# A change to a kernel

A Trainium2 kernel in raw Bass. Each change is traced through the code before it is run; then its result is given, and at the end why.

## The inputs

The reference program's inputs, by name, type and shape:

~~~text
r_dense_x: float32 [512, 128]
ids: int32 [512, 26]
tbl_0: float32 [1250, 128]
tbl_1: float32 [1000, 128]
tbl_2: float32 [1250, 128]
tbl_3: float32 [125000, 128]
tbl_4: float32 [12500, 128]
tbl_5: float32 [12500, 128]
tbl_6: float32 [12500, 128]
tbl_7: float32 [1250, 128]
tbl_8: float32 [1000, 128]
tbl_9: float32 [1000, 128]
tbl_10: float32 [1000, 128]
tbl_11: float32 [1250, 128]
tbl_12: float32 [12500, 128]
tbl_13: float32 [12500, 128]
tbl_14: float32 [12500, 128]
tbl_15: float32 [12500, 128]
tbl_16: float32 [1250, 128]
tbl_17: float32 [12500, 128]
tbl_18: float32 [1000, 128]
tbl_19: float32 [1000, 128]
tbl_20: float32 [1000, 128]
tbl_21: float32 [1250, 128]
tbl_22: float32 [1000, 128]
tbl_23: float32 [1250, 128]
tbl_24: float32 [1250, 128]
tbl_25: float32 [1000, 128]
W_top1: float32 [479, 512]
b_top1: float32 [512]
W_top2: float32 [512, 256]
b_top2: float32 [256]
W_top3: float32 [256, 1]
~~~

## The kernel

This version passes the check below.

~~~python
from contextlib import ExitStack
import concourse.bass as bass
from concourse import mybir
F32 = mybir.dt.float32
I32 = mybir.dt.int32
U32 = mybir.dt.uint32
F32R = mybir.dt.float32r
HIGH_BITS = 0xFFFFF000
ALU = mybir.AluOpType
ACT = mybir.ActivationFunctionType
P = 128
BATCH = 512
TILES = BATCH // P
FEATURES = 26
DIM = 128
SLOTS = FEATURES + 1
N1, N2 = 512, 256
C1, C2 = N1 // P, N2 // P
ONEHOT = [1, 8, 9, 10, 18, 19]
ROWS = 1000
RP = 125
RC = ROWS // RP
K = len(ONEHOT)
GATHERED = [f for f in range(FEATURES) if f not in ONEHOT]
SLOT_OF = ONEHOT + GATHERED + [FEATURES]
GROUP = 4
GROUPS = -(-(SLOTS - K) // GROUP)
PAIR = 2
BATCHES = -(-K // 2)
WHOLE = 3
SPLIT = [*range(WHOLE, K), *range(WHOLE)]
S = 4
R = P // S
FP = 32
QUADS = 4
RQ = R // QUADS
J = 4
NI = -(-SLOTS // J)
RECT = [2 * i * (i - 1) for i in range(NI + 1)]
PLACES = RECT[NI] + (J - 1) * NI
BANK = 512
def pair_places():
    for g in range(SLOTS):
        i, j = divmod(g, J)
        for f in range(g):
            place = RECT[i] + f if f < J * i else RECT[NI] + (J - 1) * i + f - J * i
            yield place, j, f, g
def dlrm_tower(nc, dense, ids, onehot_ids, tables, w1_pairs, w1_dense, b1, w2, b2, w3, out):
    with ExitStack() as ctx:
        def sb(name, shape, dt=F32):
            return ctx.enter_context(nc.sbuf_tensor(name, shape, dt))
        def sem(name):
            return ctx.enter_context(nc.semaphore(name))
        ones = sb("ones", [P, P])
        ident = sb("ident", [P, P])
        row_id = sb("row_id", [P, RC])
        raw = [sb(f"raw{i}", [RP, RC * DIM]) for i in range(WHOLE + 2)]
        raw = [raw[k if k < WHOLE else WHOLE + k % 2] for k in range(K)]
        upper = [sb(f"upper{i}", [RP, RC * DIM]) for i in range(2)]
        table_hi = [sb(f"table_hi{k}", [RP, RC * DIM], F32R) for k in range(K)]
        table_lo = [sb(f"table_lo{k}", [RP, RC * DIM], F32R) for k in range(K)]
        w1p_sb = sb("w1p_sb", [PLACES, J, N1])
        w1d_sb = sb("w1d_sb", [DIM, N1])
        w2_sb = sb("w2_sb", [P, C1, N2])
        w3_sb = sb("w3_sb", [P, C2])
        b1_sb = sb("b1_sb", [P, C1])
        b2_sb = sb("b2_sb", [P, C2])
        ids_sb = sb("ids_sb", [P, TILES, FEATURES], I32)
        id_rows = sb("id_rows", [RP, K, TILES * P], I32)
        onehot = [sb(f"onehot{b}", [RP, 2, RC, PAIR * P], F32R) for b in range(2)]
        dense_sb = sb("dense_sb", [P, TILES, DIM])
        x = [sb(f"x{b}", [P, FEATURES - K, DIM]) for b in range(2)]
        xt = [sb(f"xt{b}", [P, P, FP]) for b in range(2)]
        ahead = sb("ahead", [P, P, 2])
        dense_t = sb("dense_t", [P, S, R])
        gram = sb("gram", [P, SLOTS, R])
        pairs = sb("pairs", [P, S, PLACES])
        zt = sb("zt", [PLACES, S, J, R])
        h1 = sb("h1", [P, C1, P])
        h2 = sb("h2", [P, C2, P])
        y_row = sb("y_row", [1, BATCH])
        bank_t = [ctx.enter_context(nc.psum_tensor(f"bank_t{i}", [P, BANK], F32)) for i in range(2)]
        bank_g = [ctx.enter_context(nc.psum_tensor(f"bank_g{i}", [P, 2, BANK], F32)) for i in range(2)]
        bank_m = [ctx.enter_context(nc.psum_tensor(f"bank_m{i}", [P, BANK], F32)) for i in range(2)]
        dense_loaded = sem("dense_loaded")
        ids_loaded = sem("ids_loaded")
        table_loaded = [sem(f"table_loaded{k}") for k in range(K)]
        upper_ready = sem("upper_ready")
        hi_ready = sem("hi_ready")
        lo_ready = sem("lo_ready")
        weights_loaded = sem("weights_loaded")
        landed = [{s: sem(f"landed{b}_{s}") for s in range(K, FEATURES)} for b in range(2)]
        ones_ready = sem("ones_ready")
        const_ready = sem("const_ready")
        pads_ready = sem("pads_ready")
        id_rows_loaded = [sem(f"id_rows_loaded{i}") for i in range(3)]
        onehot_ready = sem("onehot_ready")
        looked_up = sem("looked_up")
        embedded = sem("embedded")
        ahead_moved = sem("ahead_moved")
        group_ready = sem("group_ready")
        dense_moved = sem("dense_moved")
        xt_dve, xt_act = sem("xt_dve"), sem("xt_act")
        gram_ready = sem("gram_ready")
        gram_half_ready = sem("gram_half_ready")
        gram_dve, gram_act = sem("gram_dve"), sem("gram_act")
        fold_ready = sem("fold_ready")
        pairs_dve, pairs_act = sem("pairs_dve"), sem("pairs_act")
        zt_ready = sem("zt_ready")
        zt_dve, zt_act = sem("zt_dve"), sem("zt_act")
        h1_ready = sem("h1_ready")
        h1_dve, h1_act = sem("h1_dve"), sem("h1_act")
        h2_ready = sem("h2_ready")
        h2_dve, h2_act = sem("h2_dve"), sem("h2_act")
        y_ready = sem("y_ready")
        y_done = sem("y_done")
        stored = sem("stored")
        ids_tiles = ids.rearrange("(p t) f -> p t f", t=TILES)
        dense_tiles = dense.rearrange("(p t) d -> p t d", t=TILES)
        def group_slots(g):
            return range(K + GROUP * g, min(K + GROUP * g + GROUP, SLOTS))
        def early_groups(t):
            return (0, 2, 2, GROUPS)[t]
        def group_bank(t, g):
            if g < early_groups(t):
                return (bank_t[g % 2] if g < 5 else bank_m[1])[:, :]
            return (bank_g[0][:, 0, :], bank_g[0][:, 1, :], bank_g[1][:, 0, :], bank_g[1][:, 1, :],
                    bank_m[1][:, :], bank_t[0][:, :])[g]
        def dve_groups(t):
            return range(4, 5) if t == 0 else range(0, GROUPS, 2)
        def groups_moved(t):
            by_dve = sum(len(dve_groups(i)) for i in range(t + 1))
            return by_dve, GROUPS * (t + 1) - by_dve
        def groups_after(k):
            first = 0 if k == 0 else groups_after(k - 1).stop
            return range(first, GROUPS if k == K - 1 else max(first, min(GROUPS, (0, 0, 1, 2, 3, 3, 5, 5)[k + 1])))
        def id_rows_part(u, k):
            return 2 if u else 0 if k < 2 else 1
        def batch_tables(b):
            return range(2 * b, min(2 * b + 2, K))
        split_place = {k: n for n, k in enumerate(SPLIT)}
        batches = [(u, b) for u in range(TILES // PAIR) for b in range(BATCHES)]
        batch_of = {ub: n for n, ub in enumerate(batches)}
        def load_id_rows(eng, u, ks):
            rows = onehot_ids[ks[0]:ks[-1] + 1, u * PAIR * P:(u + 1) * PAIR * P]
            eng.dma_start(id_rows[:, ks[0]:ks[-1] + 1, u * PAIR * P:(u + 1) * PAIR * P],
                          bass.AP(rows.tensor, rows.offset, [[0, RP], *[list(d) for d in rows.ap]])
                          ).then_inc(id_rows_loaded[id_rows_part(u, ks[0])], 16)
        block = ctx.enter_context(nc.Block())
        @block.sync
        def _(sp):
            sp.dma_start(ids_sb[:, :, :], ids_tiles).then_inc(ids_loaded, 16)
            for k, f in enumerate(ONEHOT):
                if k == 1:
                    load_id_rows(sp, 0, range(2, K))
                if k >= WHOLE + 2:
                    sp.wait_ge(lo_ready, split_place[k - 2] + 1)
                sp.dma_start(raw[k][:, :], tables[f].rearrange("(p c) d -> p (c d)", c=RC)).then_inc(table_loaded[k], 16)
            sp.dma_start(w1p_sb[:, :, :], w1_pairs).then_inc(weights_loaded, 16)
            sp.dma_start(w1d_sb[:, :], w1_dense).then_inc(weights_loaded, 16)
            sp.dma_start(w2_sb[:, :, :], w2.rearrange("(c p) n -> p c n", p=P)).then_inc(weights_loaded, 16)
            sp.dma_start(w3_sb[:, :], w3).then_inc(weights_loaded, 16)
            sp.dma_start(b1_sb[:, :], b1).then_inc(weights_loaded, 16)
            sp.dma_start(b2_sb[:, :], b2).then_inc(weights_loaded, 16)
            load_id_rows(sp, 1, range(K))
            sp.wait_ge(y_done, TILES)
            sp.dma_start(out.rearrange("b o -> o b"), y_row[:, :]).then_inc(stored, 16)
            sp.wait_ge(stored, 16)
        @block.gpsimd
        def _(pool):
            pool.iota(row_id[:, :], [[1, RC]], base=0, channel_multiplier=RC,
                      allow_small_or_imprecise_dtypes=True).then_inc(const_ready, 1)
            pool.wait_ge(ones_ready, 1)
            pool.affine_select(out=ident[:, :], in_=ones[:, :], compare_op=ALU.is_equal, fill=0.0, base=0,
                               pattern=[[-1, P]], channel_multiplier=1).then_inc(const_ready, 1)
            pool.wait_ge(ids_loaded, 16)
            for t in range(TILES):
                for g in range(GROUPS):
                    if t >= 2:
                        pool.wait_ge(group_ready, GROUPS * (t - 2) + g + 1)
                    for s in group_slots(g):
                        if s < FEATURES:
                            f = SLOT_OF[s]
                            pool.indirect_dma_start(
                                x[t % 2][:, s - K, :], None, tables[f][:, :],
                                bass.IndirectOffsetOnAxis(ap=ids_sb[:, t, f:f + 1], axis=0)).then_inc(landed[t % 2][s], 16)
        @block.tensor
        def _(pe):
            def look_up(u, k):
                b = k // 2
                n = batch_of[u, b]
                out = bank_t[n % 2][:, (k % 2) * PAIR * P:(k % 2 + 1) * PAIR * P]
                if (u, k) != (0, 0):
                    pe.wait_ge(onehot_ready, RC * (K * u + (k if (u, b) == (0, 0) else batch_tables(b)[-1]) + 1))
                if k == batch_tables(b)[0] and n >= 2:
                    pe.wait_ge(embedded, n - 1)
                if k == batch_tables(b)[0] and u == 1 and b > 0:
                    pe.wait_ge(xt_dve, groups_moved(1)[0])
                    pe.wait_ge(xt_act, groups_moved(1)[1])
                if u == 0 and k < WHOLE:
                    pe.wait_ge(table_loaded[k], 16)
                    for c in range(RC):
                        if k == 0:
                            pe.wait_ge(onehot_ready, c + 1)
                        mm = pe.matmul(out, raw[k][:, c * DIM:(c + 1) * DIM],
                                       onehot[n % 2].bitcast(F32)[:, k % 2, c, :], start=(c == 0), stop=(c == RC - 1))
                else:
                    if k >= WHOLE:
                        pe.wait_ge(hi_ready, split_place[k] + 1)
                    pe.wait_ge(lo_ready, split_place[k] + 1)
                    for c in range(RC):
                        for part, table in enumerate((table_hi, table_lo)):
                            mm = pe.matmul(out, table[k][:, c * DIM:(c + 1) * DIM], onehot[n % 2][:, k % 2, c, :],
                                           start=(c == 0 and part == 0), stop=(c == RC - 1 and part == 1))
                if k == batch_tables(b)[-1]:
                    mm.then_inc(looked_up, 1)
            def turn_group(t, g):
                if (t, g) == (1, 1):
                    pe.wait_ge(embedded, BATCHES + 1)
                if t == 2 and g < early_groups(t):
                    pe.wait_ge(embedded, 2 * BATCHES - 1 + g)
                if 2 <= g < min(5, early_groups(t)):
                    pe.wait_ge((xt_dve, xt_act)[g % 2], groups_moved(t - 1)[g % 2] + g // 2)
                if t in (1, 2) and g == 5:
                    pe.wait_ge(xt_dve, groups_moved(t - 1)[0] + 1)
                if t == 0 and g == 5:
                    pe.wait_ge(embedded, BATCHES)
                for n, s in enumerate(group_slots(g)):
                    if s < FEATURES:
                        pe.wait_ge(landed[t % 2][s], 16 * (t // 2) + 16)
                        rows = x[t % 2][:, s - K, :]
                    else:
                        pe.wait_ge(dense_loaded, 16)
                        rows = dense_sb[:, t, :]
                    mm = pe.transpose(group_bank(t, g)[:, n * P:(n + 1) * P], rows, ident[:, :])
                mm.then_inc(group_ready, 1)
            def grams(t):
                pe.wait_ge(xt_dve, groups_moved(t)[0])
                pe.wait_ge(xt_act, groups_moved(t)[1])
                pe.wait_ge(embedded, BATCHES * (t // PAIR + 1))
                if t == 3:
                    pe.wait_ge(ahead_moved, 1)
                for q in range(QUADS):
                    if q >= 2:
                        if t + 1 == TILES:
                            pe.wait_ge(gram_dve, t + q - 1)
                        pe.wait_ge(gram_act, QUADS * t + q - 1)
                    for n in range(RQ):
                        p0 = S * (q * RQ + n)
                        at = SLOTS * S * (n % GROUP)
                        mm = pe.matmul(bank_g[q % 2][0:FP * (S - 1) + SLOTS, n // GROUP, at:at + SLOTS * S],
                                       xt[t % 2].rearrange("d p f -> d (p f)")[:, FP * p0:FP * (p0 + S - 1) + SLOTS],
                                       xt[t % 2][:, p0:p0 + S, 0:SLOTS], start=True, stop=True)
                        if q == QUADS - 1 and n == GROUP - 1:
                            mm.then_inc(gram_half_ready, 1)
                    mm.then_inc(gram_ready, 1)
            def fold(t):
                pe.wait_ge(gram_dve, t + QUADS if t == TILES - 1 else t + 1)
                pe.wait_ge(gram_act, QUADS * t + QUADS)
                for i in range(NI):
                    g0, g1 = J * i, min(J * i + J, SLOTS)
                    mm = pe.transpose(bank_g[0][0:(g1 - g0) * R, i // GROUP, (i % GROUP) * P:(i % GROUP + 1) * P],
                                      gram[:, g0:g1, :], ident[:, :])
                    if i % GROUP == GROUP - 1 or i == NI - 1:
                        mm.then_inc(fold_ready, 1)
            def turn_pairs(t):
                pe.wait_ge(pairs_dve, t + 1)
                pe.wait_ge(pairs_act, t + 1)
                for s in range(S):
                    mm = pe.transpose(bank_g[1][0:PLACES, s // 2, (s % 2) * P:(s % 2 + 1) * P],
                                      pairs[:, s, :], ident[:, :])
                    if s % 2 == 1:
                        mm.then_inc(zt_ready, 1)
            def layer_1_dense(t, chunks):
                if t == 0:
                    pe.wait_ge(weights_loaded, 16 * 6)
                pe.wait_ge(dense_moved, t + 1)
                for n in chunks:
                    pe.matmul(bank_m[n // 2][:, (n % 2) * P:(n % 2 + 1) * P], w1d_sb[:, n * P:(n + 1) * P],
                              dense_t[:, :, :], start=(n % 2 == 0), stop=False, skip_group_check=True)
            def early_chunks(t):
                return (0, 0, 1, 2)[t]
            def layer_1_pairs(t):
                pe.wait_ge(zt_dve, t + 1)
                pe.wait_ge(zt_act, t + 1)
                for n in range(C1):
                    for j in range(J):
                        mm = pe.matmul(bank_m[n // 2][:, (n % 2) * P:(n % 2 + 1) * P], w1p_sb[:, j, n * P:(n + 1) * P],
                                       zt[:, :, j, :], start=False, stop=(j == J - 1), skip_group_check=True)
                    if n % 2 == 1:
                        mm.then_inc(h1_ready, 1)
            def layer_2(t):
                for n, m in ((0, 0), (0, 1), (1, 0), (1, 1), (2, 0), (3, 0), (2, 1), (3, 1)):
                    if (n, m) == (0, 0):
                        pe.wait_ge(h1_dve, t + 1)
                    if (n, m) == (2, 0):
                        pe.wait_ge(h1_act, t + 1)
                    mm = pe.matmul(bank_g[0][:, m, 0:P], w2_sb[:, n, m * P:(m + 1) * P], h1[:, n, :],
                                   start=(n == 0), stop=(n == C1 - 1))
                    if n == C1 - 1:
                        mm.then_inc(h2_ready, 1)
            def layer_3(t):
                for m in range(C2):
                    pe.wait_ge((h2_dve, h2_act)[m], t + 1)
                    mm = pe.matmul(bank_m[0][0:1, 0:P], w3_sb[:, m:m + 1], h2[:, m, :], start=(m == 0), stop=(m == C2 - 1))
                mm.then_inc(y_ready, 1)
            pe.wait_ge(const_ready, 2)
            pe.wait_ge(pads_ready, 4)
            for k in range(K):
                look_up(0, k)
                for g in groups_after(k):
                    turn_group(0, g)
            for t in range(TILES):
                grams(t)
                if t < 2:
                    look_up(1, 2 * t)
                if t == 2:
                    turn_group(3, 0)
                fold(t)
                if t < 2:
                    look_up(1, 2 * t + 1)
                if t == 2:
                    turn_group(3, 1)
                layer_1_dense(t, range(early_chunks(t)))
                turn_pairs(t)
                if t == 1:
                    look_up(1, 4)
                layer_1_dense(t, range(early_chunks(t), C1))
                layer_1_pairs(t)
                if t == 1:
                    for k in range(5, K):
                        look_up(1, k)
                if t < 2:
                    turn_group(t + 1, 0)
                if t == 2:
                    turn_group(3, 2)
                layer_2(t)
                if t < 2:
                    for g in range(1, GROUPS):
                        turn_group(t + 1, g)
                if t == 2:
                    for g in range(3, GROUPS):
                        turn_group(3, g)
                layer_3(t)
        def move_group(eng, eng_copy, done, t, g):
            slots = group_slots(g)
            n = len(slots)
            eng.wait_ge(group_ready, GROUPS * t + g + 1)
            move = eng_copy(xt[t % 2][:, :, slots[0]:slots[0] + n],
                            group_bank(t, g)[:, 0:n * P].rearrange("d (s p) -> d p s", p=P))
            move.then_inc(done, 1)
            if FEATURES in slots:
                eng_copy(dense_t[:, :, :],
                         group_bank(t, g)[:, (n - 1) * P:n * P].rearrange("d (r s) -> d s r", s=S)).then_inc(dense_moved, 1)
        def move_gram(eng_copy, q, s, banks=range(2)):
            rows = slice(FP * s, FP * s + SLOTS)
            src = bank_g[q % 2][rows, banks[0]:banks[-1] + 1, 0:GROUP * S * SLOTS].rearrange("f b (r s g) -> f b r s g", r=GROUP, s=S)
            r0 = q * RQ + GROUP * banks[0]
            dst = gram[rows, :, r0:r0 + GROUP * len(banks)].rearrange("f g (b r) -> f b r g", b=len(banks))
            return eng_copy(dst, src[:, :, :, s, :])
        def move_last_grams(eng, eng_copy, t, quadrants):
            for bank, ready, count in ((0, gram_half_ready, t + 1), (1, gram_ready, QUADS * t + QUADS)):
                eng.wait_ge(ready, count)
                for s in quadrants:
                    last = move_gram(eng_copy, QUADS - 1, s, range(bank, bank + 1))
            return last
        def dve_takes_part(t, q):
            return q == QUADS - 1 or t == TILES - 1
        def move_pairs(eng_copy, b):
            i0, i1 = GROUP * b, min(GROUP * b + GROUP, NI)
            for i in range(max(i0, 1), i1):
                np_ = (min(J * i + J, SLOTS) - J * i) * R
                src = bank_g[0][0:np_, b, (i - i0) * P:(i - i0 + 1) * P].rearrange("p (s f) -> p s f", s=S)
                eng_copy(pairs[0:np_, :, RECT[i]:RECT[i + 1]], src[:, :, 0:J * i])
            for j in range(1, J):
                n = (i1 if J * (i1 - 1) + j < SLOTS else i1 - 1) - i0
                rows = slice(R * j, R * j + R)
                src = bank_g[0][rows, b, 0:BANK].rearrange("p (i s f) -> p i s f", i=GROUP, s=S)
                dst = pairs[rows, :, RECT[NI]:].rearrange("p s (i f) -> p i s f", f=J - 1)
                last = eng_copy(dst[:, i0:i0 + n, :, 0:j], diagonal(bank_g[0], rows, b, J * i0, n, j))
            return last
        def diagonal(bank, rows, b, start, n, width):
            flat = bank[rows, b, :]
            ap = bass.AP(flat.tensor, flat.offset + start, [list(flat.ap[0]), [P + J, n], [FP, S], [1, width]])
            return ap
        @block.vector
        def _(dve):
            def copy(o, i):
                return dve.tensor_copy(o, i)
            def make_onehots(u, ks):
                n, i = batch_of[u, ks[0] // 2], ks[0] % 2
                dve.wait_ge(id_rows_loaded[id_rows_part(u, ks[0])], 16)
                if n >= 2:
                    dve.wait_ge(looked_up, n - 1)
                for c in range(RC):
                    dve.tensor_scalar(onehot[n % 2][:, i:i + len(ks), c, :],
                                      id_rows[:, ks[0]:ks[0] + len(ks), u * PAIR * P:(u + 1) * PAIR * P],
                                      row_id[0:RP, c:c + 1], None, ALU.is_equal).then_inc(onehot_ready, len(ks))
            def split_table(k):
                n = split_place[k]
                dve.wait_ge(table_loaded[k], 16)
                if 2 <= n < K - WHOLE + 2:
                    dve.wait_ge(hi_ready, n - 1)
                dve.tensor_scalar(upper[n % 2].bitcast(U32)[:, :], raw[k].bitcast(U32)[:, :], HIGH_BITS, None,
                                  ALU.bitwise_and).then_inc(upper_ready, 1)
                dve.wait_ge(upper_ready, n + 1)
                if k < WHOLE:
                    dve.tensor_copy(table_hi[k][:, :], upper[n % 2][:, :])
                dve.tensor_tensor(table_lo[k][:, :], raw[k][:, :], upper[n % 2][:, :], ALU.subtract).then_inc(lo_ready, 1)
            dve.memset(ones[:, :], 1.0).then_inc(ones_ready, 1)
            for b in range(2):
                dve.memset(xt[b][:, :, SLOTS:], 0.0).then_inc(pads_ready, 1)
            dve.memset(pairs[:, :, :], 0.0).then_inc(pads_ready, 1)
            dve.memset(gram[:, :, :], 0.0).then_inc(pads_ready, 1)
            dve.wait_ge(const_ready, 1)
            for k in batch_tables(0):
                make_onehots(0, [k])
            for b in range(1, BATCHES):
                for i, k in enumerate(batch_tables(b)):
                    if i == 1:
                        make_onehots(0, batch_tables(b))
                    if k >= WHOLE:
                        split_table(k)
            for t in range(TILES):
                if t == 0:
                    for k in range(WHOLE):
                        if k == WHOLE - 1:
                            for g in dve_groups(0):
                                move_group(dve, copy, xt_dve, 0, g)
                        split_table(k)
                    make_onehots(1, batch_tables(0))
                if t == 1:
                    for b in range(1, BATCHES):
                        make_onehots(1, batch_tables(b))
                for q in range(QUADS - 1):
                    if dve_takes_part(t, q):
                        dve.wait_ge(gram_ready, QUADS * t + q + 1)
                        move_gram(copy, q, 0)
                        move_gram(copy, q, 1).then_inc(gram_dve, 1)
                move_last_grams(dve, copy, t, range(2)).then_inc(gram_dve, 1)
                if t == 1:
                    dve.wait_ge(embedded, BATCHES + 1)
                    dve.tensor_copy(xt[1][:, :, 0:2], ahead[:, :, :]).then_inc(ahead_moved, 1)
                if t == 2:
                    move_group(dve, copy, xt_dve, t + 1, 0)
                dve.wait_ge(fold_ready, 2 * t + 1)
                move_pairs(copy, 0).then_inc(pairs_dve, 1)
                dve.wait_ge(zt_ready, 2 * t + 1)
                dve.tensor_copy(zt[:, 0:2, :, :], bank_g[1][0:PLACES, 0, 0:2 * P]).then_inc(zt_dve, 1)
                if t == 0:
                    dve.wait_ge(weights_loaded, 16 * 6)
                dve.wait_ge(h1_ready, 2 * t + 1)
                for n in range(2):
                    last = dve.tensor_scalar(h1[:, n, :], bank_m[0][:, n * P:(n + 1) * P], b1_sb[:, n:n + 1], 0.0,
                                             ALU.add, ALU.max)
                last.then_inc(h1_dve, 1)
                if t < 3:
                    move_group(dve, copy, xt_dve, t + 1, 2 if t == 2 else 0)
                dve.wait_ge(h2_ready, 2 * t + 1)
                dve.tensor_scalar(h2[:, 0, :], bank_g[0][:, 0, 0:P], b2_sb[:, 0:1], 0.0, ALU.add, ALU.max).then_inc(h2_dve, 1)
                for g in (range(2, GROUPS, 2) if t < 2 else range(4, GROUPS, 2) if t == 2 else ()):
                    move_group(dve, copy, xt_dve, t + 1, g)
                dve.wait_ge(y_ready, t + 1)
                dve.tensor_copy(y_row.rearrange("o (r s t) -> o t s r", s=S, t=TILES)[:, t, :, :],
                                bank_m[0][0:1, 0:P].rearrange("o (s r) -> o s r", s=S)).then_inc(y_done, 1)
        @block.scalar
        def _(act):
            def copy(o, i):
                return act.copy(o, i)
            def move_look_ups(u, b):
                n, ks = batch_of[u, b], batch_tables(b)
                act.wait_ge(looked_up, n + 1)
                for i in range(PAIR):
                    src = bank_t[n % 2][:, 0:len(ks) * PAIR * P].rearrange("d (k i p) -> d i p k", i=PAIR, p=P)
                    to = ahead if (u, b, i) == (1, 0, 1) else xt[i][:, :, ks[0]:ks[0] + len(ks)]
                    last = act.copy(to[:, :, :], src[:, i, :, :])
                last.then_inc(embedded, 1)
            def copy_upper(n):
                act.wait_ge(upper_ready, n + 1)
                act.copy(table_hi[SPLIT[n]][:, :], upper[n % 2][:, :]).then_inc(hi_ready, 1)
            load_id_rows(act, 0, batch_tables(0))
            act.dma_start(dense_sb[:, :, :], dense_tiles).then_inc(dense_loaded, 16)
            act.wait_ge(pads_ready, 4)
            copy_upper(0)
            for k in range(K):
                if 1 <= k < K - WHOLE:
                    copy_upper(k)
                if k == batch_tables(k // 2)[-1]:
                    move_look_ups(0, k // 2)
                for g in groups_after(k):
                    if g not in dve_groups(0):
                        move_group(act, copy, xt_act, 0, g)
            act.wait_ge(weights_loaded, 16 * 6)
            for t in range(TILES):
                for q in range(QUADS - 1):
                    act.wait_ge(gram_ready, QUADS * t + q + 1)
                    for s in (range(2, S) if dve_takes_part(t, q) else range(S)):
                        last = move_gram(copy, q, s)
                    last.then_inc(gram_act, 1)
                move_last_grams(act, copy, t, range(2, S)).then_inc(gram_act, 1)
                act.wait_ge(fold_ready, 2 * t + 2)
                move_pairs(copy, 1).then_inc(pairs_act, 1)
                act.wait_ge(zt_ready, 2 * t + 2)
                act.copy(zt[:, 2:4, :, :], bank_g[1][0:PLACES, 1, 0:2 * P]).then_inc(zt_act, 1)
                if t == 2:
                    move_group(act, copy, xt_act, t + 1, 1)
                if t < 2:
                    move_look_ups(1, t)
                act.wait_ge(h1_ready, 2 * t + 2)
                for n in range(2, 4):
                    last = act.activation(h1[:, n, :], bank_m[1][:, (n - 2) * P:(n - 1) * P], ACT.Relu, bias=b1_sb[:, n:n + 1])
                last.then_inc(h1_act, 1)
                if t == 1:
                    move_look_ups(1, 2)
                act.wait_ge(h2_ready, 2 * t + 2)
                act.activation(h2[:, 1, :], bank_g[0][:, 1, 0:P], ACT.Relu, bias=b2_sb[:, 1:2]).then_inc(h2_act, 1)
                for g in (range(1, GROUPS, 2) if t < 2 else range(3, GROUPS, 2) if t == 2 else ()):
                    move_group(act, copy, xt_act, t + 1, g)
def kernel(**inputs):
    import numpy as np
    import concourse.bacc as bacc
    from concourse.bass_utils import run_bass_kernel_spmd
    w1 = np.asarray(inputs["W_top1"])
    n_pairs = SLOTS * (SLOTS - 1) // 2
    w1_pairs = np.zeros((PLACES, J, N1), w1.dtype)
    for place, j, f, g in pair_places():
        a, b = sorted((SLOT_OF[f], SLOT_OF[g]))
        w1_pairs[place, j] = w1[a * SLOTS - a * (a + 1) // 2 + b - a - 1]
    data = {
        "dense": np.asarray(inputs["r_dense_x"]),
        "ids": np.asarray(inputs["ids"]),
        "onehot_ids": np.asarray(inputs["ids"])[:, ONEHOT].T.reshape(K, P, TILES).transpose(0, 2, 1).reshape(K, TILES * P),
        "w1_pairs": w1_pairs,
        "w1_dense": w1[n_pairs:],
        "b1": np.asarray(inputs["b_top1"]).reshape(C1, P).T,
        "w2": np.asarray(inputs["W_top2"]),
        "b2": np.asarray(inputs["b_top2"]).reshape(C2, P).T,
        "w3": np.asarray(inputs["W_top3"]).reshape(C2, P).T,
    }
    for f in range(FEATURES):
        data[f"table_{f}"] = np.asarray(inputs[f"tbl_{f}"])
    nc = bacc.Bacc("TRN2", target_bir_lowering=False, num_devices=1)
    arrays, aps = {}, {}
    for name, a in data.items():
        arrays[f"in_{name}"] = np.ascontiguousarray(a)
        aps[name] = nc.dram_tensor(f"in_{name}", a.shape, mybir.dt.from_np(a.dtype), kind="ExternalInput").ap()
    out = nc.dram_tensor("out_y", (BATCH, 1), F32, kind="ExternalOutput").ap()
    dlrm_tower(nc, aps["dense"], aps["ids"], aps["onehot_ids"], [aps[f"table_{f}"] for f in range(FEATURES)], aps["w1_pairs"],
               aps["w1_dense"], aps["b1"], aps["w2"], aps["b2"], aps["w3"], out)
    r = run_bass_kernel_spmd(nc, [arrays], core_ids=[0])
    return r.results[0]["out_y"]
~~~

## The check

Each version is built for the chip and then run in the instruction-level simulator with its race detector on. The run must end, and the outputs must be finite and agree with the reference within bounds. A version can fail by a data race, a semaphore race, a deadlock, NaN or inf, wrong values, a read of memory that it has not written, or a refusal by the build. The simulator fills memory that was never written with NaN and refuses most reads of bytes that still belong to an earlier tile.

## Change 1, to the kernel above

~~~diff
--- before.py
+++ after.py
@@ -102,7 +102,6 @@
         dense_moved = sem("dense_moved")
         xt_dve, xt_act = sem("xt_dve"), sem("xt_act")
         gram_ready = sem("gram_ready")
-        gram_half_ready = sem("gram_half_ready")
         gram_dve, gram_act = sem("gram_dve"), sem("gram_act")
         fold_ready = sem("fold_ready")
         pairs_dve, pairs_act = sem("pairs_dve"), sem("pairs_act")
@@ -241,22 +240,15 @@
                 if t == 3:
                     pe.wait_ge(ahead_moved, 1)
                 for q in range(QUADS):
-                    if q >= 2:
-                        if t + 1 == TILES:
-                            pe.wait_ge(gram_dve, t + q - 1)
-                        pe.wait_ge(gram_act, QUADS * t + q - 1)
-                    for n in range(RQ):
-                        p0 = S * (q * RQ + n)
-                        at = SLOTS * S * (n % GROUP)
-                        mm = pe.matmul(bank_g[q % 2][0:FP * (S - 1) + SLOTS, n // GROUP, at:at + SLOTS * S],
-                                       xt[t % 2].rearrange("d p f -> d (p f)")[:, FP * p0:FP * (p0 + S - 1) + SLOTS],
-                                       xt[t % 2][:, p0:p0 + S, 0:SLOTS], start=True, stop=True)
-                        if q == QUADS - 1 and n == GROUP - 1:
-                            mm.then_inc(gram_half_ready, 1)
+                    for r in range(RQ):
+                        for a in range(S):
+                            p = S * (q * RQ + r) + a
+                            mm = pe.matmul(bank_g[q // 2][FP * a:FP * a + FP, q % 2, SLOTS * r:SLOTS * (r + 1)],
+                                           xt[t % 2][:, p, :], xt[t % 2][:, p, 0:SLOTS], start=True, stop=True)
                     mm.then_inc(gram_ready, 1)
             def fold(t):
-                pe.wait_ge(gram_dve, t + QUADS if t == TILES - 1 else t + 1)
-                pe.wait_ge(gram_act, QUADS * t + QUADS)
+                pe.wait_ge(gram_dve, QUADS // 2 * (t + 1))
+                pe.wait_ge(gram_act, QUADS // 2 * (t + 1))
                 for i in range(NI):
                     g0, g1 = J * i, min(J * i + J, SLOTS)
                     mm = pe.transpose(bank_g[0][0:(g1 - g0) * R, i // GROUP, (i % GROUP) * P:(i % GROUP + 1) * P],
@@ -305,7 +297,7 @@
                     mm = pe.matmul(bank_m[0][0:1, 0:P], w3_sb[:, m:m + 1], h2[:, m, :], start=(m == 0), stop=(m == C2 - 1))
                 mm.then_inc(y_ready, 1)
             pe.wait_ge(const_ready, 2)
-            pe.wait_ge(pads_ready, 4)
+            pe.wait_ge(pads_ready, 3)
             for k in range(K):
                 look_up(0, k)
                 for g in groups_after(k):
@@ -352,20 +344,10 @@
             if FEATURES in slots:
                 eng_copy(dense_t[:, :, :],
                          group_bank(t, g)[:, (n - 1) * P:n * P].rearrange("d (r s) -> d s r", s=S)).then_inc(dense_moved, 1)
-        def move_gram(eng_copy, q, s, banks=range(2)):
-            rows = slice(FP * s, FP * s + SLOTS)
-            src = bank_g[q % 2][rows, banks[0]:banks[-1] + 1, 0:GROUP * S * SLOTS].rearrange("f b (r s g) -> f b r s g", r=GROUP, s=S)
-            r0 = q * RQ + GROUP * banks[0]
-            dst = gram[rows, :, r0:r0 + GROUP * len(banks)].rearrange("f g (b r) -> f b r g", b=len(banks))
-            return eng_copy(dst, src[:, :, :, s, :])
-        def move_last_grams(eng, eng_copy, t, quadrants):
-            for bank, ready, count in ((0, gram_half_ready, t + 1), (1, gram_ready, QUADS * t + QUADS)):
-                eng.wait_ge(ready, count)
-                for s in quadrants:
-                    last = move_gram(eng_copy, QUADS - 1, s, range(bank, bank + 1))
-            return last
-        def dve_takes_part(t, q):
-            return q == QUADS - 1 or t == TILES - 1
+        def move_gram(eng, eng_copy, done, t, q):
+            eng.wait_ge(gram_ready, QUADS * t + q + 1)
+            src = bank_g[q // 2][:, q % 2, 0:SLOTS * RQ].rearrange("p (r g) -> p g r", g=SLOTS)
+            eng_copy(gram[:, :, RQ * q:RQ * (q + 1)], src).then_inc(done, 1)
         def move_pairs(eng_copy, b):
             i0, i1 = GROUP * b, min(GROUP * b + GROUP, NI)
             for i in range(max(i0, 1), i1):
@@ -411,7 +393,6 @@
             for b in range(2):
                 dve.memset(xt[b][:, :, SLOTS:], 0.0).then_inc(pads_ready, 1)
             dve.memset(pairs[:, :, :], 0.0).then_inc(pads_ready, 1)
-            dve.memset(gram[:, :, :], 0.0).then_inc(pads_ready, 1)
             dve.wait_ge(const_ready, 1)
             for k in batch_tables(0):
                 make_onehots(0, [k])
@@ -432,12 +413,8 @@
                 if t == 1:
                     for b in range(1, BATCHES):
                         make_onehots(1, batch_tables(b))
-                for q in range(QUADS - 1):
-                    if dve_takes_part(t, q):
-                        dve.wait_ge(gram_ready, QUADS * t + q + 1)
-                        move_gram(copy, q, 0)
-                        move_gram(copy, q, 1).then_inc(gram_dve, 1)
-                move_last_grams(dve, copy, t, range(2)).then_inc(gram_dve, 1)
+                for q in range(1, QUADS, 2):
+                    move_gram(dve, copy, gram_dve, t, q)
                 if t == 1:
                     dve.wait_ge(embedded, BATCHES + 1)
                     dve.tensor_copy(xt[1][:, :, 0:2], ahead[:, :, :]).then_inc(ahead_moved, 1)
@@ -480,7 +457,7 @@
                 act.copy(table_hi[SPLIT[n]][:, :], upper[n % 2][:, :]).then_inc(hi_ready, 1)
             load_id_rows(act, 0, batch_tables(0))
             act.dma_start(dense_sb[:, :, :], dense_tiles).then_inc(dense_loaded, 16)
-            act.wait_ge(pads_ready, 4)
+            act.wait_ge(pads_ready, 3)
             copy_upper(0)
             for k in range(K):
                 if 1 <= k < K - WHOLE:
@@ -492,12 +469,8 @@
                         move_group(act, copy, xt_act, 0, g)
             act.wait_ge(weights_loaded, 16 * 6)
             for t in range(TILES):
-                for q in range(QUADS - 1):
-                    act.wait_ge(gram_ready, QUADS * t + q + 1)
-                    for s in (range(2, S) if dve_takes_part(t, q) else range(S)):
-                        last = move_gram(copy, q, s)
-                    last.then_inc(gram_act, 1)
-                move_last_grams(act, copy, t, range(2, S)).then_inc(gram_act, 1)
+                for q in range(0, QUADS, 2):
+                    move_gram(act, copy, gram_act, t, q)
                 act.wait_ge(fold_ready, 2 * t + 2)
                 move_pairs(copy, 1).then_inc(pairs_act, 1)
                 act.wait_ge(zt_ready, 2 * t + 2)
~~~

### Trace

1. The diff, in order.
- `gram_half_ready` is deleted.
- `grams`: the waits on `gram_dve`/`gram_act` for `q >= 2` go. One wide matmul per `r` becomes four, writing `bank_g[q // 2][FP*a:FP*a+FP, q % 2, 27r:27r+27]`.
- `fold`: both waits become `2 * (t + 1)`.
- PE waits `pads_ready` 3 instead of 4.
- `move_gram` is rewritten as one copy per q over 128 partitions. `move_last_grams` and `dve_takes_part` go.
- DVE: the memset of `gram` goes, and its gram loop takes q = 1, 3.
- ACT: `pads_ready` 3, and its gram loop takes q = 0, 2.

2. Remaining users of the deleted names. `gram_half_ready` was incremented in `grams` and waited in `move_last_grams`, and both places go. `dve_takes_part` was used only in the two replaced loops. `move_gram` now has five parameters, and both callers pass five. Nothing dangles.

3. Shapes of the new matmul. P=128, S=4, R=32, RQ=8, FP=32, SLOTS=27. Stationary `xt[t%2][:, p, :]` is [128, 32], moving `xt[t%2][:, p, 0:SLOTS]` is [128, 27], output [32, 27]. First trip q=0, r=0, a=0: p=0, partitions 0:32, columns 0:27 of bank_g[0] bank 0. Middle trip q=1, r=3, a=2: p=4·11+2=46, partitions 64:96, columns 81:108 of bank_g[0] bank 1. Last trip q=3, r=7, a=3: p=127, partitions 96:128, columns 189:216 of bank_g[1] bank 1. The output fits in 512 fp32 words.

4. Is an output starting at partition 32, 64 or 96 legal? The Trainium skill, in "TensorE: Matmul & The Clock Gate", takes the column tile from the output's start partition, at 0/32/64/96, and it reports small-M packing that way. The contraction starts at SBUF partition 0 and spans all 128 rows, so the row position is 0. A 32-column stationary fits each tile. It is a new form for this kernel, so a little builder risk remains, but the stated rule admits it.

5. Do the four tiles in one bank disturb each other's bits or collide? Each matmul is its own group, `start=True, stop=True`. A start clears bits over the bank in its own 32-partition quadrant; no later matmul accumulates there, so data stays. All four are full-height row tiles, while the PSUM page's warning concerns different row tiles writing one bank; different column tiles may share a bank. It closes.

6. Does the layout in `gram` stay the same? Formerly partition 32s+f held slot f of item 4r+s, with `gram[.., g, r]`. Now partition 32a+f, column 27r+g of bank q holds slots f, g of item 4(8q+r)+a. The source `"p (r g) -> p g r", g=SLOTS` has 216/27=8, giving [128, 27, 8]. The destination `gram[:, :, 8q:8q+8]` is [128, 27, 8]. For q=3 it covers r 24:32. Element for element it is the old content.

7. Who writes rows 27..31 of each quadrant, with the memset removed? The stationary now includes columns 27..31 of `xt`, which `dve.memset(xt[b][:, :, SLOTS:], 0.0)` zeroes; PE waits on pads first. Those products are 0 provided the 27 real slots are finite, which the wait on groups and on `embedded` supplies. The copy takes all 128 partitions, so q=0..3 fill every word of `gram` before `fold` reads it.

8. Count of `pads_ready`. Increments left: two for `xt`, one for `pairs`, total 3. PE and ACT both wait 3. The `pairs` memset is the third, so ACT's writes to `pairs` remain behind it.

9. Semaphore counts. Per t PE adds 4 to `gram_ready`. ACT waits 4t+1 and 4t+3; DVE waits 4t+2 and 4t+4. Each adds 2 to its own semaphore. `fold` waits 2(t+1): t=0 → 2, t=1 → 4, t=3 → 8. Totals after t=3 are 8 and 8. `gram_ready` rides on the a=3 matmul; the Trainium skill says matmuls complete in program order, so the other three tiles are done too.

10. Are the removed in-loop waits needed? Within one t, q maps to four distinct banks: no bank is written twice. The old reuse through `q % 2` is gone. While PE writes q=1 (bank_g[0] bank 1), ACT reads bank 0. ACT and DVE never read the same bank for grams either.

11. Previous users of those four banks, for t=0: `turn_group(0, 0..3)` put transposes in exactly them. `grams(0)` waits `xt_dve` 1 and `xt_act` 5, covering all moves. For t=1: groups 2 and 3 use bank_g[1] and are covered by the groups_moved waits; bank_g[0] held layer 2, whose readers are awaited through `h2_dve`, `h2_act` in `layer_3(0)`. For t=3 all groups use bank_t or bank_m[1]; bank_g[1] last held `turn_pairs(2)`, covered by `zt_dve`/`zt_act` in `layer_1_pairs(2)`, and `layer_3(2)` covers bank_g[0].

12. Next users. Between `grams` and `fold`, `look_up` and `turn_group(3, 0)` touch bank_t only. `fold` writes bank_g[0] after all four gram moves; `turn_pairs` writes bank_g[1] later still.

13. Two engines writing `gram` in interleaved free ranges: ACT takes r 0:8 and 16:24, DVE 8:16 and 24:32, so the bytes are disjoint. Overwriting at t+1 needs `fold(t)` finished: DVE has waited `fold_ready` 2t+1, ACT 2t+2, and the new `gram_ready` follows every transpose on PE.

14. Does `xt[1][:, :, 0:2] = ahead` at t=1 lose a guard? DVE's q=3 move waits `gram_ready` 8, so every matmul of `grams(1)` has read `xt[1]`. ACT's `move_look_ups` at t=0 come after `zt_ready`, hence after `grams(0)`.

15. Cycles? `grams` now waits on nothing produced after it starts. `make_onehots` at t=1 waits `looked_up` up to 4, met by `look_up(1, 1)` at t=0. `look_up(1, 2)` gets its one-hots before DVE's gram moves. PE, DVE and ACT all advance.

16. Weighing. The bank, semaphore, layout and initialization questions all close. The riskiest new access is the column-tiled output at `FP * a`, admitted by the start-partition rule; the riskiest removal is the `gram` memset, covered by the full copy `gram[:, :, RQ * q:RQ * (q + 1)]` and the zeroed pads of `xt`. The forecast is a pass.

Verdict before the run: it passes the check (chance of passing: 92 in 100).

### Result

The version failed with a data race.

~~~text
PsumBankConflict: PSUM bank conflict (core 0): PE WRITE(bank_t0) and the earlier Activation READ(bank_t0) both use PSUM bank 0, partitions 0-31, and nothing orders them: the earlier instruction is Activation instruction #35 and engine PE is only synchronized with Activation instructions through #34.
Prior Instruction I-1728 : ACT TensorCopy out=[dt.float32@dense_t_set:[[128, 128], [1, 128]]] in=[dt.float32@bank_t0_set:[[512, 128], [1, 4], [4, 32]]]  update:S[dense_moved]++1
Current Instruction I-874 :  PE Matmult wait:S[lo_ready]>=6 out=[dt.float32@bank_t0_set:[[512, 128], [1, 256]]] in=[dt.float32r@onehot0_set:[[4096, 125], [1, 256]], dt.float32r@table_hi2_set:[[1024, 125], [1, 128]]] start_tensor_calc=True stop_tensor_calc=False tile_size=(128, 128) tile_position=(0, 0) 
~~~

## Trying a fix

PE's write is `look_up(1, 2)`: `split_place[2] + 1` is 6, and n = 4 selects `bank_t[0]`. ACT #35 is the `dense_t` copy of `move_group` for t=1, g=5, read from that bank. It follows the copy carrying `xt_act`, so `grams(1)` and `look_up`, which wait on `xt_act`, reach only #34. The deleted `pe.wait_ge(gram_act, QUADS * t + q - 1)` had also covered the dense copy, because ACT's gram moves follow it. `layer_1_dense` waits on `dense_moved` too late. The same slip threatens t=2: `turn_group(3, 0)` rewrites `bank_t[0]` after `grams(2)`. PE needs `dense_moved` at t + 1 before either write. A wait in `grams` serves both, without restoring the waits inside its loop.

~~~diff
--- before.py
+++ after.py
@@ -240,4 +240,5 @@
                 if t == 3:
                     pe.wait_ge(ahead_moved, 1)
+                pe.wait_ge(dense_moved, t + 1)
                 for q in range(QUADS):
                     for r in range(RQ):
~~~

Each tile adds one `dense_moved` increment, from ACT's copy directly after the last `xt_act` copy of group 5, so t + 1 is reached before ACT needs any result of `grams(t)`; no cycle arises. Both later writes of `bank_t[0]` are then ordered. For t=0 and t=3, the wait only precedes the one in `layer_1_dense`. The remaining risk is a fault hidden behind this one, chiefly in the column-tiled matmuls, but those ran in `grams(0)` and `grams(1)` before the message. Chance of passing: 93 in 100.

The patched version passed the check.

The run confirms that the race is gone and that the new wait brings no deadlock; it was not run on a chip. The patch cures the fault but adds more order than needed: `grams` can no longer overlap the dense copy, though only `look_up(1, 2)` and `turn_group(3, 0)` lacked the order, and at t=0 and t=3 `layer_1_dense` would wait in time. No run showed the gap at t=2, or tested its cover alone.

## Why change 1 failed

The deciding rule is the PSUM page's in the Trainium skill: a TensorE write and a ScalarE read of one bank and quadrant must be ordered. The passing kernel met it through `pe.wait_ge(gram_act, QUADS * t + q - 1)`: at t=1, q=2 it waits for 5, an increment that ACT makes after the dense copy. A chip is exposed to `PSUM_COLLISION` or wrong `dense_t`, although the 128 gram matmuls in between probably hide it.

The trace in hindsight. Step 10 asked "Are the removed in-loop waits needed?" and tested only the `bank_g` reuse they appear to serve. It assumed they ordered nothing else. Step 12 then had the exact place in hand: "Between `grams` and `fold`, `look_up` and `turn_group(3, 0)` touch bank_t only". It treated that as a closure, without asking who last read `bank_t`. The printed `group_bank` puts group 5 of tiles 0, 1 and 2 in `bank_t[0]`, and `move_group` reads it again after `.then_inc(done, 1)`. Setting that beside the waits of both later writers shows the gap.

Step 11's "covering all moves" holds for groups 0 to 3 of tile 0, but the `xt_act` count does not cover a dense copy. Step 15 checked `look_up(1, 2)` for progress only. Step 16's claim that the bank and semaphore questions all close therefore falls. The findings of steps 4 to 8 on column tiles, layout, `gram` coverage and the pad count hold, and the patched version passes with them unchanged.

To carry over. When a change removes a wait on a later increment of an in-order engine, list every earlier instruction on that engine it also covered, especially a second read issued after the increment that the remaining waits use, and check that another path orders each later access that conflicts with one of them, such as a write by another engine to the same PSUM bank and quadrant.
